# A change to a kernel

A Trainium2 kernel in raw Bass. Each change is traced through the code before it is run; then its result is given, and at the end why.

## The inputs

The reference program's inputs, by name, type and shape:

~~~text
x: float32 [64, 32, 256]
ctx_1024: float32 [64, 257, 256]
mask_BxS2_bf1: bool [64, 257]
L0_xattn_ln_x_g: float32 [256]
L0_xattn_ln_x_b: float32 [256]
L0_xattn_ln_l_g: float32 [256]
L0_xattn_ln_l_b: float32 [256]
L0_xattn_qn_g: float32 [64]
L0_xattn_kn_g: float32 [64]
L0_xattn_Wq: float32 [256, 1024]
L0_xattn_Wkv: float32 [256, 2048]
L0_xattn_Wout: float32 [1024, 256]
L0_xattn_bout: float32 [256]
L0_attn_Wq: float32 [256, 256]
L0_attn_Wk: float32 [256, 256]
L0_attn_Wv: float32 [256, 256]
L0_attn_Wo: float32 [256, 256]
L0_attn_qn_w: float32 [16]
L0_attn_kn_w: float32 [16]
L0_ffn_gate_w: float32 [256, 64]
L0_ffn_shared_gate_w: float32 [256, 1]
L0_ffn_shared_gate_up_w: float32 [256, 1024]
L0_ffn_shared_down_w: float32 [512, 256]
L0_ffn_expert_gate_up_w: float32 [64, 256, 256]
L0_ffn_expert_down_w: float32 [64, 128, 256]
L1_xattn_wq: float32 [256, 16, 64]
L1_xattn_wk: float32 [256, 16, 64]
L1_xattn_wv: float32 [256, 16, 64]
L1_xattn_wo: float32 [16, 64, 256]
L1_xattn_bo: float32 [256]
L1_attn_c_attn_w: float32 [768, 256]
L1_attn_c_attn_b: float32 [768]
L1_attn_q2l_w: float32 [32, 16]
L1_attn_q2l_b: float32 [32]
L1_attn_kv2l_w: float32 [32, 16]
L1_attn_kv2l_b: float32 [32]
L1_attn_l2o_w: float32 [16, 32]
L1_attn_l2o_b: float32 [16]
L1_attn_wqk_w: float32 [32, 32]
L1_attn_wqk_b: float32 [32]
L1_attn_cproj_w: float32 [256, 256]
L1_attn_cproj_b: float32 [256]
L1_ffn_weight: float32 [256, 256]
L1_ffn_aux_weight1: float32 [256, 256]
L1_ffn_aux_weight2: float32 [256, 256]
L1_ffn_bias: float32 [256]
~~~

## The kernel

This version passes the check below. Parts that the changes do not touch are left out, as marked.

~~~python
from collections import namedtuple
from contextlib import ExitStack, contextmanager
import numpy as np
import concourse.bass as bass
from concourse import mybir
F32 = mybir.dt.float32
BF16 = mybir.dt.bfloat16
U32 = mybir.dt.uint32
F32R = mybir.dt.float32r
U8 = mybir.dt.uint8
ALU = mybir.AluOpType
ACT = mybir.ActivationFunctionType
AX = mybir.AxisListType
P = 128
B, S, D = 64, 32, 256
# ... lines 16 to 18 left out
H, DH = 16, 64
INNER = H * DH
NP_ = INNER // P
# ... lines 22 to 24 left out
GB = 8
NG = B // GB
GT = GB * S
# ... lines 28 to 39 left out
        self.all = ctx.enter_context(nc.psum_tensor("banks", [P, 8, 512], F32))
        self.bank = [self.all[:, 2 * i:2 * i + 2, :] for i in range(4)]
# ... lines 42 to 78 left out
def inv_root(nc, pool, neg_half, out, value, scale, shift, op, done_scaled, n_scaled, done):
    nc.gpsimd.tensor_scalar(out, value, scale, shift, ALU.mult, op).then_inc(done_scaled, 1)
# ... lines 81 to 114 left out
def past(engine, sem, value):
    if not isinstance(value, int) or value > 0:
        engine.wait_ge(sem, value)
# ... lines 118 to 175 left out
    def keys(n, k, i, banks=key_bank):
# ... lines 177 to 245 left out
    def keys(n, k, i, banks=key_bank):
# ... lines 247 to 316 left out
        def past(engine, sem, value):
            if not isinstance(value, int) or value > 0:
                engine.wait_ge(sem, value)
# ... lines 320 to 770 left out
def cross_keyed(kit, stage, weights, front, plain, after):
# ... lines 772 to 778 left out
    with kit.stage() as st:
        own = kit.buffers(
            st, oT=([P, NP_, GT], F32), mix=([P, FC, H, GT], F32), r_hi=([P, 2, KF, D], F32R), r_lo=([P, 2, KF, D], F32R),
# ... lines 782 to 796 left out
        with nc.Block(no_gpsimd_drain=True) as block:
# ... lines 798 to 924 left out
            def _(act):
                f = keyed_scalar(front, act)
                def exps(n, i):
                    act.wait_ge(s.ntop, n * 2 + (i + 1))
                    for c in (2 * i, 2 * i + 1):
                        nc.scalar.activation(m.score[:, c, :], m.score[:, c, :], ACT.Exp, bias=m.ntop[:, c:c + 1], accum_out=m.mass[:, c:c + 1]).then_inc(s.p, 1)
# ... lines 931 to 937 left out
                def mixed(n, j):
                    for f, done in enumerate((s.mix0, s.mix1)):
                        act.wait_ge(s.mix_ps, n * FC + (f + 1))
                        nc.scalar.copy(m.mix[:, f, :, j * S:(j + 1) * S], mix_bank[f].rearrange("p (h q) -> p h q", h=H)).then_inc(done, 1)
                def group(g, is_in):
                    for j in range(GB):
                        n, k = g * GB + j, j % 2
                        if j > 0 or n == 0:
                            exps(n, 0)
                            exps(n, 1)
# ... lines 948 to 964 left out
                    for i in range(0, NP_ // 2, 2):
                        if is_in(GB):
                            exps(g * GB + GB, i // 2)
# ... lines 968 to 971 left out
            def _(pe):
# ... lines 973 to 999 left out
                def mix(n, k, f, loads):
                    part = slice(f * P, (f + 1) * P)
                    if f == 0:
                        pe.wait_ge(s.r_lo, n + 1)
                        pe.wait_ge(stack_in[k], loads * 64)
                    terms = [(r[:, k, t, part], p[:, t, :], done, n * KF + (t + 1)) for t, r, p, done in (
                        (0, m.r_hi, m.p_hi, s.p_hi), (0, m.r_lo, m.p_hi, None), (1, m.r_hi, m.p_hi, s.p_hi), (1, m.r_lo, m.p_hi, None),
                        (0, m.r_hi, m.p_lo, s.p_lo), (1, m.r_hi, m.p_lo, s.p_lo))]
                    terms.append((m.tails[:, k, part], m.p_tail[:], s.t_lo, n + 1))
                    for at, (lhsT, rhs, done, count) in enumerate(terms):
                        if f == 0 and done is not None:
                            pe.wait_ge(done, count)
                        mm = nc.tensor.matmul(mix_bank[f], lhsT, rhs, start=(at == 0), stop=(at == len(terms) - 1))
                    mm.then_inc(s.mix_ps, 1)
                def project(g, more):
                    pe.wait_ge(s.mix0, (g + 1) * GB)
                    pe.wait_ge(s.mix1, (g + 1) * GB)
                    pe.wait_ge(s.rkb, (g + 1) * (GB * 2) + (2 if more else 0))
                    pe.wait_ge(s.ss, (g + 1) * GB + (2 if more else 0))
                    for i in range(NP_ // 2):
                        if i >= 2:
                            pe.wait_ge(s.o_dve if i % 2 else s.o_act, g * (NP_ // 4) + i // 2)
                        for pr in (2 * i, 2 * i + 1):
                            for half in range(2):
                                h = 2 * pr + half
                                for f in range(FC):
                                    mm = nc.tensor.matmul(key_bank[i % 2][half * DH:(half + 1) * DH, (pr % 2) * GT:(pr % 2 + 1) * GT],
                                                          wm.wv[:, f, h * DH:(h + 1) * DH], m.mix[:, f, place(h), :], start=(f == 0), stop=(f == FC - 1),
                                                          skip_group_check=True)
                        mm.then_inc(s.o_ps, 1)
                    for i in range(GT // P):
                        for pr in range(NP_):
                            if i == 0 and pr % 2 == 0:
                                pe.wait_ge(s.o_dve if pr // 2 % 2 else s.o_act, g * (NP_ // 4) + (pr // 4 + 1))
                            mm = nc.tensor.matmul(out_bank[i][:, 0:D], m.oT[:, pr, i * P:(i + 1) * P], wm.wo[:, pr, :], start=(pr == 0), stop=(pr == NP_ - 1))
                        mm.then_inc(s.x_ps, 1)
                def group(g, is_in):
                    for j in range(GB):
# ... lines 1038 to 1056 left out
                        mix(n, k, 0, uses(g, j, 2))
# ... lines 1058 to 1061 left out
                        mix(n, k, 1, 0)
                        if is_in(j + 1):
                            scores(n + 1, 1 - k, (j + 1) % GB, (n + 1) // QB + 1)
                    project(g, is_in(GB))
                groups(pe, group)
def cross_plain(kit, stage, kept, weights, w_q, norm, turning, after):
# ... lines 1068 to 1072 left out
    with kit.stage() as st:
        with ExitStack() as before:
            rotary = RotaryProducts(kit, before, turning)
        m = kit.buffers(
            st, mix=([P, FC, H, GT], F32), qT=([P, NP_, GT], F32), qk=([P, FC, GB, H, S], F32),
# ... lines 1078 to 1091 left out
        def past(engine, sem, value):
            if value > 0:
                engine.wait_ge(sem, value)
# ... lines 1095 to 1099 left out
        with nc.Block(no_gpsimd_drain=True) as block:
# ... lines 1101 to 1119 left out
            def _(dve):
# ... lines 1121 to 1202 left out
                rotary.take(dve)
                total(0)
                added(0)
                rotary.biases(dve)
                rotary.rest(dve)
# ... lines 1208 to 1210 left out
                rotary.low(dve)
# ... lines 1212 to 1279 left out
            def _(act):
# ... lines 1281 to 1286 left out
                def exps(n, h):
                    k = n % 2
                    act.wait_ge(s.ntop, n * 2 + (h + 1))
                    if h == 0:
                        past(act, s.pT_ps, (n - 1) * KF)
                    for c in range(h * HALF, (h + 1) * HALF):
                        nc.scalar.activation(m.prob[:, k, c, :], score[h][:, c - h * HALF, 0:CTX], ACT.Exp, bias=m.ntop[:, k, c:c + 1],
                                             accum_out=m.mass[:, k, c:c + 1]).then_inc(s.p, 1)
# ... lines 1295 to 1299 left out
                def mixed(n, j):
                    for f, done in enumerate((s.mix0, s.mix1)):
                        act.wait_ge(s.mix_ps, n * FC + (f + 1))
                        nc.scalar.activation(m.mix[:, f, :, j * S:(j + 1) * S], kit.bank[3][:, f, :].rearrange("p (h q) -> p h q", h=H), ACT.Identity,
# ... lines 1304 to 1308 left out
                def step(g, j, n, inside, more):
                    if inside:
# ... lines 1311 to 1315 left out
                        exps(n + 1, 0)
                        exps(n + 1, 1)
                        mixed(n, j)
                    elif more:
# ... lines 1320 to 1322 left out
                        exps(n + 1, 0)
                        mixed(n, j)
                        exps(n + 1, 1)
# ... lines 1326 to 1332 left out
                rotary.load(act)
                rotary.take_rest(act)
                rotary.high(act)
                rotary.mid(act)
# ... lines 1337 to 1340 left out
                exps(0, 0)
                exps(0, 1)
# ... lines 1343 to 1345 left out
            def _(pe):
# ... lines 1347 to 1381 left out
                def mix(n):
                    k = n % 2
                    pe.wait_ge(s.r_lo, n + 1)
                    past(pe, s.mix0, n)
                    past(pe, s.mix1, n)
                    for f in range(FC):
                        part = slice(f * P, (f + 1) * P)
                        terms = [(w[:, k, t, part], p[:, t, :], done, n * KF + (t + 1)) for t, w, p, done in (
                            (0, m.r_hi, m.p_hi, s.p_hi), (0, m.r_lo, m.p_hi, None), (1, m.r_hi, m.p_hi, s.p_hi), (1, m.r_lo, m.p_hi, None),
                            (0, m.r_hi, m.p_lo, s.p_lo), (1, m.r_hi, m.p_lo, s.p_lo))]
                        for at, (lhsT, rhs, done, count) in enumerate(terms):
                            if f == 0 and done is not None:
                                pe.wait_ge(done, count)
                            mm = nc.tensor.matmul(kit.bank[3][:, f, :], lhsT, rhs, start=(at == 0), stop=(at == len(terms) - 1))
                        mm.then_inc(s.mix_ps, 1)
# ... lines 1397 to 1416 left out
                def project(g):
                    pe.wait_ge(s.mix0, (g + 1) * GB)
                    pe.wait_ge(s.mix1, (g + 1) * GB)
                    for i in range(NP_ // 2):
                        if i >= 2:
                            pe.wait_ge(s.o_dve if i % 2 else s.o_act, g * (NP_ // 4) + i // 2)
                        for pr in (2 * i, 2 * i + 1):
                            for half in range(2):
                                h = 2 * pr + half
                                for f in range(FC):
                                    mm = nc.tensor.matmul(spread[half * DH:(half + 1) * DH, i % 2, (pr % 2) * GT:(pr % 2 + 1) * GT],
                                                          wm.wv[:, f, h * DH:(h + 1) * DH], m.mix[:, f, h, :], start=(f == 0), stop=(f == FC - 1),
                                                          skip_group_check=True)
                        mm.then_inc(s.o_ps, 1)
                    for i in range(GN):
                        for pr in range(NP_):
                            if i == 0 and pr % 2 == 0:
                                pe.wait_ge(s.o_dve if pr // 2 % 2 else s.o_act, g * (NP_ // 4) + (pr // 4 + 1))
                            mm = nc.tensor.matmul(kit.bank[3][:, i, 0:D], oT[:, pr, i * P:(i + 1) * P], wm.wo[:, pr, :], start=(pr == 0), stop=(pr == NP_ - 1))
                        mm.then_inc(s.x_ps, 1)
                def step(g, j, n, inside, more):
                    if inside:
# ... lines 1439 to 1453 left out
                        mix(n)
                    elif more:
# ... lines 1456 to 1460 left out
                        mix(n)
                        scores(n + 1, 1)
                    else:
                        probs_T(n)
                        mix(n)
                rotary.products(pe)
                pe.wait_ge(rotary.s.out1, 3)
# ... lines 1468 to 1476 left out
                groups(step, project)
class PlainWeights:
    rotary = False
# ... lines 1480 to 1493 left out
class RotaryWeights:
    rotary = True
# ... lines 1496 to 1604 left out
def self_attention(kit, stage, weights, norm, ahead, extra, after):
    nc = kit.nc
    X = kit.X
    rotary, wm = weights.rotary, weights.m
# ... lines 1609 to 1611 left out
    QK = 1024 if rotary else 512
    GN = GT // P
    with kit.stage() as st:
# ... lines 1615 to 1617 left out
        if rotary:
# ... lines 1619 to 1624 left out
        s = kit.sems(stage, "zero one masked gain qb xl xlT_ps xlT qk_ps v_ps sq raw v ss scaled rss lat cosed turned qk qT_ps kT_ps qrT qrT_ps qT kT s_ps "
                     "top shift p mass rmass prob pT y_ps yT o_ps biased x_add passed")
        n_zero = 1 if rotary else 2
# ... lines 1628 to 1631 left out
        def past(engine, sem, value):
            if value > 0:
                engine.wait_ge(sem, value)
# ... lines 1635 to 1637 left out
        with nc.Block(no_gpsimd_drain=True) as block:
            @block.vector
            def _(dve):
                if rotary:
# ... lines 1642 to 1659 left out
                def queries_keys(n):
                    if rotary:
# ... lines 1662 to 1672 left out
                def shifted(n):
# ... lines 1674 to 1677 left out
                    nc.vector.tensor_tensor(m.score[:].rearrange("p (a c) k -> p a c k", a=BT), score,
                                            m.top[:].rearrange("p (a c) -> p a c", a=BT).unsqueeze(3).to_broadcast([P, BT, HC, S]), ALU.subtract).then_inc(s.shift, 1)
# ... lines 1680 to 1689 left out
                def add(n):
                    dve.wait_ge(s.o_ps, n + 1)
                    if rotary:
# ... lines 1693 to 1695 left out
                def step(n, has):
                    if has(1):
                        shifted(n + 1)
                    if has(-1):
                        add(n - 1)
                    if has(1):
                        softmax(n + 1)
                    if has(6):
                        rows(n + 6)
                    if has(3):
                        queries_keys(n + 3)
                    if has(4):
                        if rotary:
# ... lines 1709 to 1711 left out
                if rotary:
# ... lines 1713 to 1720 left out
            def _(pool):
                def inner(n):
                    if rotary:
                        pool.wait_ge(s.lat, n * 2 + 2)
                        past(pool, s.qk, n)
                        lat, turn = (x[:].rearrange("p h (i e) -> p h i e", e=2) for x in (r.lat, r.turn))
                        for e in range(2):
                            nc.gpsimd.tensor_tensor(turn[:, :, :, e], lat[:, :, :, 1 - e], wm.sin[:, e, :].unsqueeze(1).to_broadcast([P, 2 * H, 16]), ALU.mult).then_inc(s.turned, 1)
                    else:
                        pool.wait_ge(s.ss, n + 1)
                        past(pool, s.qk, n - 1)
                        inv_root(nc, pool, kit.neg_half[:, 0:2 * H], r.rss[:, n % 2, :], r.ss[:], 1.0 / 16, float(np.finfo(np.float32).eps), ALU.add, s.scaled, n + 1, s.rss)
                def bias(n):
                    pool.wait_ge(s.xl, n + 1)
                    nc.gpsimd.tensor_tensor(X[:, n, :], X[:, n, :], wm.bo[:], ALU.add).then_inc(s.biased, 1)
                def step(n, has):
                    if rotary and has(2):
                        bias(n + 2)
                    if has(4):
                        inner(n + 4)
                    if has(-2) and n % GN == 1:
                        after.root(pool, n - 3, GN, (n - 3) // GN)
                if rotary:
                    nc.gpsimd.memset(r.one[:], 1.0).then_inc(s.one, 1)
                    pool.wait_ge(weights.loaded, weights.count)
                if not rotary:
                    nc.gpsimd.memset(m.v[:], 0.0).then_inc(s.zero, 1)
                    nc.gpsimd.memset(m.qk[:], 0.0).then_inc(s.zero, 1)
                ahead(pool)
                steps(step)
                after.root(pool, NT - GN, GN, NG - 1)
            @block.scalar
            def _(act):
                def rows_T(n):
                    act.wait_ge(s.xlT_ps, n + 1)
                    past(act, s.qk_ps, (n - 1) * (2 if rotary else 1))
                    nc.scalar.copy(m.xlT[:, n % 2].rearrange("p f t -> p (f t)"), kit.psum(0)[:, 0:D]).then_inc(s.xlT, 1)
                def inner(n):
                    if rotary:
                        past(act, s.turned, n * 2)
                        for i in range(2):
                            act.wait_ge(s.qk_ps, n * 2 + i + 1)
                            if i == 1:
                                act.wait_ge(s.cosed, n * 2 + 1)
                            nc.scalar.copy(r.lat[:, i * H:(i + 1) * H, :], kit.psum(2 + i).rearrange("p (h l) -> p h l", h=H)).then_inc(s.lat, 1)
                    else:
                        act.wait_ge(s.qk_ps, n + 1)
                        past(act, s.ss, n)
                        nc.scalar.activation(r.sq[:], kit.psum(2), ACT.Square).then_inc(s.sq, 1)
                        past(act, s.qk, n - 1)
                        nc.scalar.copy(r.raw[:, n % 2], kit.psum(2)).then_inc(s.raw, 1)
                def values(n):
                    act.wait_ge(s.v_ps, n + 1)
                    if n == 0:
                        act.wait_ge(s.zero, n_zero)
                    past(act, s.y_ps, n - VB + 1)
                    src = kit.psum(1)[:, D:2 * D].rearrange("p (a i e) -> p a i e", i=2, e=EV)
                    dst = m.v[:, n % VB].rearrange("p (a i) l -> p a i l", i=2)
                    for i in range(2):
                        nc.scalar.copy(dst[:, :, i, i * EV:(i + 1) * EV], src[:, :, i, :]).then_inc(s.v, 1)
                def queries_T(n):
                    act.wait_ge(s.qT_ps, n + 1)
                    if rotary:
                        past(act, s.qrT_ps, n)
                        nc.scalar.copy(r.qrT[:], kit.psum(2)).then_inc(s.qrT, 1)
                    else:
                        act.wait_ge(s.gain, 1)
                        past(act, s.s_ps, n - 1)
                        nc.scalar.activation(m.qT[:, n % 2].rearrange("p c t -> p (c t)"), kit.psum(2), ACT.Identity, scale=r.gain[:]).then_inc(s.qT, 1)
                def keys_T(n):
                    act.wait_ge(s.kT_ps, n + 1)
                    past(act, s.s_ps, n - 1)
                    nc.scalar.copy(m.kT[:, n % 2].rearrange("p c t -> p (c t)"), kit.psum(3)).then_inc(s.kT, 1)
                def latent_T(n):
                    act.wait_ge(s.qrT_ps, n + 1)
                    if n == 0:
                        act.wait_ge(s.qb, 1)
                    past(act, s.s_ps, n - 1)
                    nc.scalar.activation(m.qT[:, n % 2].rearrange("p c t -> p (c t)"), kit.psum(2), ACT.Identity, bias=r.qb[:], scale=LS).then_inc(s.qT, 1)
                def exps(n):
                    act.wait_ge(s.shift, n + 1)
                    past(act, s.pT, n)
                    nc.scalar.activation(m.prob[:].rearrange("p h k -> p (h k)"), m.score[:].rearrange("p h k -> p (h k)"), ACT.Exp).then_inc(s.p, 1)
                def mix_T(n):
                    act.wait_ge(s.y_ps, n + 1)
                    past(act, s.o_ps, n)
                    nc.scalar.copy(m.yT[:].rearrange("p f (b q) -> p b f q", b=BT), mixed).then_inc(s.yT, 1)
# ... lines 1808 to 1826 stand in the diff
                        extra.second_copy(act)
                steps(step)
            @block.tensor
            def _(pe):
                def rows_T(n):
                    pe.wait_ge(s.xl, n + 1)
                    past(pe, s.xlT, n)
                    for f in range(FC):
                        mm = nc.tensor.transpose(kit.psum(0)[:, f * P:(f + 1) * P], m.xl[:, n % 2, f * P:(f + 1) * P], kit.ident[:])
                    mm.then_inc(s.xlT_ps, 1)
                def product(out, n, columns, bias):
                    if rotary:
                        nc.tensor.matmul(out, r.one[:], wm.b[:, columns], start=True, stop=False)
                    for f in range(FC):
                        mm = nc.tensor.matmul(out, m.xlT[:, n % 2, f, :], w[:, f, columns], start=(f == 0 and not rotary), stop=(f == FC - 1))
                    return mm
                def values(n):
                    pe.wait_ge(s.xlT, n + 1)
                    past(pe, s.x_add, n - 4)
                    past(pe, s.v, n * 2)
                    product(kit.psum(1)[:, D:2 * D], n, slice(QK, QK + D), rotary).then_inc(s.v_ps, 1)
                def project(n):
                    pe.wait_ge(s.xlT, n + 1)
                    past(pe, s.qT, n - 1)
                    past(pe, s.kT, n - 1)
                    if rotary:
                        past(pe, s.lat, n * 2)
                        past(pe, s.cosed, n * 2)
                    else:
                        past(pe, s.raw, n)
                    for i in range(QK // 512):
                        product(kit.psum(2 + i), n, slice(i * 512, (i + 1) * 512), rotary).then_inc(s.qk_ps, 1)
                def queries_keys_T(n, more):
                    pe.wait_ge(s.qk, n + 1)
                    if more:
                        if rotary:
                            pe.wait_ge(s.lat, n * 2 + 4)
                            pe.wait_ge(s.cosed, n * 2 + 4)
                        else:
                            pe.wait_ge(s.raw, n + 2)
                    for i, done in enumerate((s.qT_ps, s.kT_ps)):
                        for c in range(HC):
                            mm = nc.tensor.transpose(kit.psum(2 + i)[:, c * P:(c + 1) * P], m.qk[:, n % 2, (i * HC + c) * BT:(i * HC + c + 1) * BT, :].rearrange("p h l -> p (h l)"), kit.ident[:])
                        mm.then_inc(done, 1)
                def latent_T(n):
                    pe.wait_ge(s.qrT, n + 1)
                    nc.tensor.matmul(kit.psum(2), wm.wqk[:], r.qrT[:], start=True, stop=True).then_inc(s.qrT_ps, 1)
                def scores(n):
                    if n == 0 and extra is not None:
# ... lines 1876 to 1881 stand in the diff
                            pe.wait_ge(s.masked, 1)
                        for a in range(BT):
                            nc.tensor.matmul(kit.all[:, 4 + a, 0:P], kit.ident16[:], r.causal[:].rearrange("p c k -> p (c k)"), start=True, stop=False, skip_group_check=True)
                    for c in range(HC):
                        for b in range(BT):
                            for a in range(BT):
                                rows, tokens = slice(a * S, (a + 1) * S), slice(b * S, (b + 1) * S)
                                mm = nc.tensor.matmul(score[tokens, a, c, :], m.qT[rows, n % 2, c, tokens], m.kT[rows, n % 2, c, tokens],
                                                      start=not rotary, stop=True, skip_group_check=True)
                    mm.then_inc(s.s_ps, 1)
                def mix(n, more):
                    pe.wait_ge(s.pT, n + 1)
                    if more:
                        pe.wait_ge(s.shift, n + 2)
                    for f in range(FC):
                        for i in range(2):
                            for a in range(BT):
                                for b in range(BT):
                                    rows, part, h = slice(b * S, (b + 1) * S), slice(a * S, (a + 1) * S), f * 2 * BT + 2 * a + i
                                    mm = nc.tensor.matmul(mixed[part, b, f, :], m.v[rows, n % VB, h, :], m.pT[rows, n % 2, place(h), :],
                                                          start=(i == 0), stop=(i == 1), skip_group_check=True)
                    mm.then_inc(s.y_ps, 1)
                def output(n):
                    pe.wait_ge(s.yT, n + 1)
                    pe.wait_ge(s.v, min(n + 5, NT) * 2)
                    past(pe, s.x_add, n)
                    for f in range(FC):
                        mm = nc.tensor.matmul(kit.psum(1)[:, 0:D], m.yT[:, f, :], wm.wo[:, f, :], start=(f == 0), stop=(f == FC - 1))
                    mm.then_inc(s.o_ps, 1)
                def step(n, has):
                    if has(1):
                        scores(n + 1)
                    if has(2):
                        queries_keys_T(n + 2, has(3))
                    if has(5):
# ... lines 1917 to 1929 stand in the diff
                        extra.second_product(pe)
                if rotary:
                    pe.wait_ge(s.one, 1)
                pe.wait_ge(weights.loaded, weights.count)
                steps(step)
class MapWeights:
    def __init__(self, kit, stack):
        self.kit = kit
        self.m = kit.buffers(stack, wT=([P, FC, D], F32), a1T=([P, FC, D], F32), a2=([P, FC, D], F32), b=([P, D], F32), a12=([P, FC, D], F32), w=([P, FC, D], F32))
        self.loaded, self.count = kit.semaphore("map_loaded"), 64
        self.a12_ps, self.a12, self.w_ps, self.w = (kit.semaphore(f"map_{n}") for n in ("a12_ps", "a12", "w_ps", "w"))
        self.bank = [kit.psum(6), kit.psum(7)]
    def load(self, engine):
        m, d = self.m, self.kit.dram
        for sb, src in ((m.wT, d.weightT), (m.a1T, d.aux1T), (m.a2, d.aux2)):
            engine.dma_start(sb[:], src.rearrange("(f p) n -> p f n", p=P)).then_inc(self.loaded, 16)
        engine.dma_start(m.b[:], d.map_b.partition_broadcast(P)).then_inc(self.loaded, 16)
    def product(self, lhsT, rhs, bank, done):
        for i in range(FC):
            for f in range(FC):
                mm = self.kit.nc.tensor.matmul(bank[:, i * D:(i + 1) * D], lhsT[:, f, i * P:(i + 1) * P], rhs[:, f, :], start=(f == 0), stop=(f == FC - 1))
        mm.then_inc(done, 1)
    def first_product(self, pe):
        pe.wait_ge(self.loaded, self.count)
        self.product(self.m.a1T, self.m.a2, self.bank[0], self.a12_ps)
    def second_product(self, pe):
        pe.wait_ge(self.a12, 1)
        self.product(self.m.wT, self.m.a12, self.bank[1], self.w_ps)
    def first_copy(self, act):
        act.wait_ge(self.a12_ps, 1)
        self.kit.nc.scalar.copy(self.m.a12[:], self.bank[0].rearrange("p (f n) -> p f n", f=FC)).then_inc(self.a12, 1)
    def second_copy(self, act):
        act.wait_ge(self.w_ps, 1)
        self.kit.nc.scalar.copy(self.m.w[:], self.bank[1].rearrange("p (f n) -> p f n", f=FC)).then_inc(self.w, 1)
def tanh_map(kit, weights, norm):
    nc, d = kit.nc, kit.dram
    X = kit.X
    TB, AHEAD = 4, 3
    with kit.stage() as st:
        wm = weights.m
        m = kit.buffers(st, xl=([P, TB, D], F32), xlT=([P, TB, FC, P], F32), h=([P, TB, D], F32), y=([P, TB, D], F32), out=([P, TB, D], F32))
        s = kit.sems("map", "xl xlT_ps xlT h_ps h y out")
        stored = kit.several("map", "stored", TB)
        def past(engine, sem, value):
            if value > 0:
                engine.wait_ge(sem, value)
        with nc.Block(no_gpsimd_drain=True) as block:
            @block.sync
            def _(sp):
                for n in range(NT):
                    sp.wait_ge(s.out, n + 1)
                    sp.dma_start(d.out_tiles[n], m.out[:, n % TB, :]).then_inc(stored[n % TB], 16)
                for k in range(TB):
                    sp.wait_ge(stored[k], 16 * (NT // TB))
            @block.vector
            def _(dve):
                def rows(n):
                    past(dve, s.xlT_ps, n - TB + 1)
                    norm.rows(m.xl[:, n % TB, :], n).then_inc(s.xl, 1)
                norm.ready(dve, NG)
                for n in range(TB):
                    rows(n)
                for n in range(NT):
                    dve.wait_ge(s.h_ps, n + 1)
                    past(dve, s.y, n - TB + 1)
                    nc.vector.tensor_tensor(m.h[:, n % TB, :], kit.psum(4 + n % TB)[:, 0:D], wm.b[:], ALU.add).then_inc(s.h, 1)
                    if n + TB < NT:
                        rows(n + TB)
            @block.gpsimd
            def _(pool):
                for n in range(NT):
                    pool.wait_ge(s.y, n + 1)
                    past(pool, stored[n % TB], 16 * (n // TB))
                    nc.gpsimd.tensor_tensor(m.out[:, n % TB, :], X[:, n, :], m.y[:, n % TB, :], ALU.add).then_inc(s.out, 1)
            @block.scalar
            def _(act):
                def rows_T(n):
                    act.wait_ge(s.xlT_ps, n + 1)
                    past(act, s.h_ps, n - TB + 1)
                    nc.scalar.copy(m.xlT[:, n % TB].rearrange("p f t -> p (f t)"), kit.psum(n % TB)[:, 0:D]).then_inc(s.xlT, 1)
# ... lines 2010 to 2066 left out
def route(kit, weights, norm, kept, early):
# ... lines 2068 to 2074 left out
    with kit.stage() as st:
# ... lines 2076 to 2081 left out
        s = kit.sems("moe", "c_set xl ring_ps ring lg_ps logit best rest chosen place_ps far keep placed place key spot address shift e sgate_e sgate1 sgate weighed mass rmass w "
# ... lines 2083 to 2085 left out
        with nc.Block(no_gpsimd_drain=True) as block:
# ... lines 2087 to 2099 left out
            def _(dve):
# ... lines 2101 to 2176 left out
                nc.vector.tensor_tensor(share, share, m.best[:, :, 0:1].to_broadcast([P, NT, E_]), ALU.subtract).then_inc(s.shift, 1)
# ... lines 2178 to 2234 left out
            def _(act):
# ... lines 2236 to 2275 left out
                act.wait_ge(s.shift, 1)
# ... lines 2277 to 2282 left out
            def _(pe):
# ... lines 2284 to 2329 left out
                def inner(n, part):
                    g, i = n // SN, n % SN
                    if i == 0 and part == 0:
                        pe.wait_ge(s.ring, RING["rows", g, 1] + 1)
                    if n > 0:
                        pe.wait_ge(s.gated if part == 0 else s.up, n)
                    for f in range(FC):
                        mm = nc.tensor.matmul(kit.psum(4 + part), wm.sgu[:, f, part * IS + i * P:part * IS + (i + 1) * P], m.xlT[:, f, g * GS:(g + 1) * GS], start=(f == 0), stop=(f == FC - 1))
                    mm.then_inc(s.gate_ps if part == 0 else s.up_ps, 1)
# ... lines 2339 to 2353 left out
                inner(0, 0)
                logits(1)
                inner(0, 1)
                places(0)
                inner(1, 0)
                rows_T(2, 0)
                rows_T(2, 1)
                inner(1, 1)
# ... lines 2362 to 2364 left out
                inner(2, 0)
                rows_T(3, 0)
                rows_T(3, 1)
                inner(2, 1)
# ... lines 2369 to 2371 left out
                inner(3, 0)
                inner(3, 1)
                places(3)
                keys_T(2)
                inner(4, 0)
                inner(4, 1)
                keys_T(3)
                for n in range(5, 8):
                    inner(n, 0)
                    inner(n, 1)
                for g in range(GN):
# ... lines 2383 to 2391 left out
                    for n in range(SN * (g + 2), min(SN * (g + 3), SN * GN)):
                        inner(n, 0)
                        inner(n, 1)
# ... lines 2395 to 2500 left out
def build(nc, dram):
    d = dram
    with ExitStack() as ctx:
        kit = Kit(nc, ctx, dram)
        with kit.stage() as outer:
            norms = named({stage: Norm(kit, stage, outer) for stage in ("sa0", "moe", "lq1", "sa1", "map")})
            kept = kit.buffers(outer, token=([CAP, E_], U32), address=([P, NT, TOPK], U32))
            with kit.stage() as st:
                plain = PlainWeights(kit, st)
                with kit.stage() as inner:
                    kit.last_kT = inner.enter_context(nc.sbuf_tensor("last_kT", [P, NP_, B], F32))
                    cross = CrossWeights(kit, inner, "xa0", True)
                    front = KeyedFront(kit, inner, "xa0", cross)
                    latent_queries(kit, cross, front, lambda engine: cross.load(engine, d.Wkv[:, INNER:2 * INNER], d.Wout, d.bout))
                    cross_keyed(kit, "xa0", cross, front, plain, norms.sa0)
                mix = MixtureWeights(kit, st)
                self_attention(kit, "sa0", plain, norms.sa0, mix.load, None, norms.moe)
                mixture(kit, kept, mix, norms.moe)
            with kit.stage() as st:
                turning = RotaryWeights(kit, st)
                with kit.stage() as inner:
                    cross = CrossWeights(kit, inner, "xa1", False)
# ... lines 2523 to 2578 left out
~~~

## The check

Each version is built for the chip and then run in the instruction-level simulator with its race detector on. The run must end, and the outputs must be finite and agree with the reference within bounds. A version can fail by a data race, a semaphore race, a deadlock, NaN or inf, wrong values, a read of memory that it has not written, or a refusal by the build. The simulator fills memory that was never written with NaN and refuses most reads of bytes that still belong to an earlier tile.

## Change 1, to the kernel above

~~~diff
--- before.py
+++ after.py
@@ -1808,19 +1808,28 @@
                 def step(n, has):
                     if has(2):
                         queries_T(n + 2)
-                    if has(1):
+                    if rotary and has(1):
                         exps(n + 1)
                     if has(2):
                         keys_T(n + 2)
+                    if not rotary and has(1):
+                        exps(n + 1)
                     if has(5):
                         rows_T(n + 5)
-                    if has(0):
-                        mix_T(n)
-                    if rotary and has(2):
-                        latent_T(n + 2)
-                    if has(4):
-                        values(n + 4)
-                        inner(n + 4)
+                    if rotary:
+                        if has(0):
+                            mix_T(n)
+                        if has(2):
+                            latent_T(n + 2)
+                        if has(4):
+                            values(n + 4)
+                            inner(n + 4)
+                    else:
+                        if has(4):
+                            inner(n + 4)
+                            values(n + 4)
+                        if has(0):
+                            mix_T(n)
                     if extra is not None and n == -4:
                         extra.first_copy(act)
                     if extra is not None and n == -3:
@@ -1876,6 +1885,7 @@
                         pe.wait_ge(extra.w, 1)
                     pe.wait_ge(s.qT, n + 1)
                     pe.wait_ge(s.kT, n + 1)
+                    past(pe, s.shift, n)
                     past(pe, s.yT, n - 1)
                     if rotary:
                         if n == 0:
@@ -1917,13 +1927,20 @@
                         rows_T(n + 5)
                     if has(-1):
                         output(n - 1)
-                    if has(0):
-                        mix(n, has(1))
-                    if rotary and has(2):
-                        latent_T(n + 2)
-                    if has(4):
-                        values(n + 4)
-                        project(n + 4)
+                    if rotary:
+                        if has(0):
+                            mix(n, has(1))
+                        if has(2):
+                            latent_T(n + 2)
+                        if has(4):
+                            values(n + 4)
+                            project(n + 4)
+                    else:
+                        if has(4):
+                            project(n + 4)
+                            values(n + 4)
+                        if has(0):
+                            mix(n, has(1))
                     if extra is not None and n == -4:
                         extra.first_product(pe)
                     if extra is not None and n == -3:
~~~

### Trace

1. Hunks in order.
 - ACT `step`, non-rotary: `exps(n + 1)` moves behind `keys_T(n + 2)`. This touches s.shift, s.p, s.kT, m.prob and m.kT.
 - ACT `step`, non-rotary: the tail becomes `inner(n + 4)`, `values(n + 4)`, `mix_T(n)`. This touches s.sq, s.raw, s.v, s.yT and PSUM 1 and 2. The rotary order stays the same.
 - PE `scores`: new `past(pe, s.shift, n)`, for both kinds.
 - PE `step`, non-rotary: the tail becomes `project(n + 4)`, `values(n + 4)`, `mix(n, has(1))`. This touches m.xlT, PSUM 1, PSUM 2, `mixed`, s.qk_ps, s.v_ps and s.y_ps.

2. `exps` behind `keys_T`: does anything lose an order that s.kT used to carry? Take the first trips. `scores(0)` is at PE step -1 and `scores(1)` at step 0. No `mix` has run by then, and `past(pe, s.yT, n - 1)` with n=1 waits for nothing.
 Formerly ACT at step -1 ran `exps(0)`, which waits `s.shift` 1, and only then `keys_T(1)`. So the wait for s.kT 2 in `scores(1)` implied that `shifted(0)` had read the score banks. Now s.kT 2 may arrive before that read, and DVE and PE could meet in one bank. The new `past(pe, s.shift, n)` gives 1 for n=1, which is `shifted(0)`, and restores that order. For n=0 it waits for nothing, rightly.

3. Can the new wait hang? `scores(n+1)` at PE step n wants s.shift n+1, from `shifted(n)`, which heads DVE step n-1 and needs the scores of PE step n-1. For later trips `mix(n-1, more)` had already waited for shift n+1. In the rotary stage too the wait points backward, so it adds no cycle.

4. `keys_T(n + 2)` ahead of `exps(n + 1)`: is there a cycle through DVE? `keys_T(n+2)` needs kT_ps n+3, from `queries_keys_T(n+2)` at PE step n. That waits s.qk n+3, from `queries_keys(n+2)` at DVE step n-1, and raw n+4, from `inner(n+3)` at ACT step n-1. DVE step n then wants s.p n+2 for `softmax(n+1)` (its body is left out), and that comes after `keys_T(n+2)`. Every need is of an earlier step or of an earlier place in the same step. No cycle.

5. PE now runs `project` before `values`. Both read `m.xlT[:, n % 2]`. ACT `rows_T(n)` overwrites that slot after only `past(act, s.qk_ps, (n - 1) * (2 if rotary else 1))`.
 Take rows_T(2) at ACT step -3. It waits qk_ps 1, so project(0) has finished. Formerly values(0) was issued before project(0), and matmuls complete in program order, so qk_ps 1 covered both. Now values(0) follows project(0), and qk_ps 1 says nothing about it. Does rows_T(2) overwrite slot 0 under values(0)?
 At ACT step -4, ACT itself ran `values(0)`, which begins with `act.wait_ge(s.v_ps, n + 1)`, that is v_ps 1. This wait precedes rows_T(2) in ACT's own stream. Generally rows_T(n+5) at step n follows ACT values(n+3) at step n-1, which waited v_ps n+4. The slot's last reader is exactly values(n+3). For the last trip, rows_T(NT-1) at step NT-6 follows values(NT-3) at step NT-7. Ordered throughout, by a line other than the evident one.

6. PSUM bank 1 is shared by values (columns D to 2D) and output (0 to D). PE order is still output(n-1), then values(n+4).
 - values(n+4) waits x_add n, so add(n-1) has read the bank, and v 2(n+4), so ACT has read the previous values.
 - output(n) waits v min(n+5, NT)*2, so ACT has read values(n+4) before PE writes the bank.
 - DVE's add(n) reads only after output(n), hence not beside ACT's read.
 As the Trainium skill's PSUM page states, different engines collide by bank and quadrant, not by address. These waits separate them at that level.

7. Can values(n+4), now before mix(n), hang on x_add n? That is add(n-1) in DVE step n, behind shifted(n+1). shifted(n+1) needs s_ps n+2, from scores(n+1), which heads PE step n. add(n-1) needs o_ps n, from output(n-1), earlier in PE step n. output(n-1) needs yT n, from mix_T(n-1), the last item of ACT step n-1. That mix_T needs mix(n-1) from PE step n-1. Nothing asks for mix(n). No cycle.

8. V slots: ACT values(n+4) writes `m.v[:, n % VB]` after `past(act, s.y_ps, n - VB + 1)`, that is y_ps n+5-VB. VB is left out. With VB of 5 it wants mix(n-1), done a step before. With VB of 4 it wants mix(n), which needs pT n+1 and shift n+2. Neither depends on ACT's values(n+4) copy, since exps(n), at ACT step n-1, precedes it. Either size proceeds.
 Is v ready for mix(n)? values(n+4) on PE waits v 2(n+4), which covers v through n+3. When has(4) is false, output(n-1) waited min(n+4, NT)*2, which covers n.

9. PSUM 2 and 3. project(n+4) waits qT n+3 and kT n+3, from ACT's transposed copies at step n, before `inner`. It also waits raw n+4. The next transposes, queries_keys_T(n+3), wait raw n+5, from inner(n+4). The square's read precedes the raw copy on ACT, whose queue the skill calls strict FIFO. Moving inner ahead of values changes none of these numbers.
 At the end, queries_keys_T(NT-1, False) follows scores(NT-2), which waited qT NT-1 and kT NT-1, so both banks have been read.

10. `mixed` and the score banks: mix(n) waits shift n+2 while more follows. scores(n+2) waits yT n+1, so mix_T(n) has read `mixed` first. mix_T(n) waits o_ps n for the yT buffer, and output(n-1) is already earlier in PE step n. The later place of mix_T harms none of this.

11. One carried order remains: `act.wait_ge(s.zero, n_zero)` stands in values(0), with n_zero 2 covering the memset of m.qk. Formerly it preceded inner(0), so s.raw 1 implied that the memset was complete. Now inner(0) runs first. Can DVE's queries_keys(0) write m.qk under the memset?
 The non-rotary waits of queries_keys are left out. On Pool, both memsets precede `inner(0)`, whose inv_root increments s.rss. Each Q7 core serves its own partitions in sequence, so a finished later Pool instruction implies that every core finished the memset. The normalised queries need rss. The printed lines show no race, though DVE's own wait stays unseen.

12. The operands are unchanged and no new buffer appears, so legality and space are untouched. In sa0 `extra` is None, so no map product interleaves. The rotary path keeps its order and gains only a redundant wait.

13. Weighing: the two lost orders are met by the new s.shift wait (step 2) and by ACT's own v_ps wait (step 5). The riskiest access is rows_T's write of m.xlT beside the later values matmuls, closed by `act.wait_ge(s.v_ps, n + 1)`. The residual doubt is the zeroing of m.qk, where a race would be the failure. The forecast is a pass.

Verdict before the run: it passes the check (chance of passing: 80 in 100).

### Result

The version passed the check. It also gave the right result on a Trainium2 chip.

## Why change 1 passed

A near version failed with a data race:

~~~text
PsumBankConflict: PSUM bank conflict (core 0): PE WRITE(banks) and the earlier DVE READ(banks) both use PSUM bank 4, partitions 0-31, and nothing orders them: the earlier instruction is DVE instruction #2383 and engine PE is only synchronized with DVE instructions through #2380.
Prior Instruction I-23025 : DVE TensorTensor wait:S[sa0_top]>=1 out=[dt.float32@score_22981_set:[[512, 128], [1, 512]]] in=[dt.float32@banks_set+2048:[[4096, 128], [512, 4], [1, 128]], dt.float32@top_22982_set:[[16, 128], [1, 16], [0, 32]]] op=AluOpType.subtract  update:S[sa0_shift]++1
[cut]
~~~

From that version to this one:

~~~diff
--- before.py
+++ after.py
@@ -1886,4 +1886,5 @@
                     pe.wait_ge(s.qT, n + 1)
                     pe.wait_ge(s.kT, n + 1)
+                    past(pe, s.shift, n)
                     past(pe, s.yT, n - 1)
                     if rotary:
~~~

The easiest place to break is `scores(1)` against `shifted(0)`. Before the change, ACT ran `exps(n + 1)` ahead of `keys_T(n + 2)`. At step -1 `exps(0)` therefore waited for `s.shift` 1 before `keys_T(1)` could raise `s.kT` to 2, and the line `pe.wait_ge(s.kT, n + 1)` in `scores(1)` also ordered PE behind DVE's read of the score banks. Hunk 1 puts `keys_T` first in the plain stage, so `s.kT` 2 no longer implies that read.

The added `past(pe, s.shift, n)` states the order directly: `scores(1)` waits for `s.shift` 1, which `shifted(0)` raises when its subtraction completes. Later trips were already covered, because `mix(n-1, more)` waits for `s.shift` n+1. Only the first pair lacked an order.

The near version differs by that one line. Its message names the DVE subtract that waits `S[sa0_top]>=1` and updates `sa0_shift`, which is `shifted(0)`, against a PE write in bank 4. PE was synchronized with DVE only through #2380, while the read is #2383. The PE instruction is not named; it is likely the first matmuls of `scores(1)`. The rule, that two engines must be ordered within one bank and quadrant, comes from the message and from the Trainium skill's PSUM page.

The trace in hindsight. The forecast was right. Step 2 decided it: it found that `s.kT` 2 no longer carried the order and closed it with the new wait, the very fault that the near run shows. Step 3 rightly found no cycle and that later trips were already covered. Recounted, one step is false in a word. Step 5 says that `rows_T(n)` overwrites the slot after only the `s.qk_ps` wait, but its first line, `act.wait_ge(s.xlT_ps, n + 1)`, waits for transposes that PE issues after `values(n-2)`, the slot's last reader, and matmuls complete in program order.

Step 13 named `m.xlT` as the riskiest access. Its closing line, `act.wait_ge(s.v_ps, n + 1)`, holds, but the `s.xlT_ps` wait already closes that access, so it was not the riskiest; the near run broke at the score banks. Step 11 rested on the left-out body of `queries_keys`, and step 8 on the unseen `VB`, of which it tried 4 and 5. The simulator pass settles step 11's doubt for the checker, and the chip run gave right values there.

To carry over. When two copies on one engine are swapped, check which other engine's bank reuse relied on the later copy's semaphore to imply the earlier one's wait, and count the first trips, where a steady-state wait such as the one in `mix` has not yet run.
